# A change to a kernel

A Trainium2 kernel in Tile. Each change is traced through the code before it is run; then its result is given, and at the end why.

## The inputs

From the reference program:

~~~python
kernel_name = 'mk_macaron_d1_jaxref_r4_6a38c8'
~~~

The reference program's inputs, by name, type and shape:

~~~text
L0_attn_resid: float32 [2, 1024, 1024]
L0_attn_Wq: float32 [1024, 1024]
L0_attn_Wk: float32 [1024, 256]
L0_attn_Wv: float32 [1024, 256]
L0_attn_Wo: float32 [1024, 1024]
L0_ffn_gate_w: float32 [8, 1024]
L0_ffn_base_w: float32 [1024, 1024]
L0_ffn_base_b: float32 [1024]
L0_ffn_lora_A: float32 [8, 16, 1024]
L0_ffn_lora_B: float32 [8, 1024, 16]
~~~

## The kernel

This version passes the check below.

~~~python
from collections import deque
from contextlib import ExitStack
import concourse.bass as bass
import concourse.tile as tile
from concourse import bass_isa, mybir
from concourse.masks import make_identity
from concourse._compat import with_exitstack
FP = mybir.dt.float32
FPR = mybir.dt.float32r
HP = mybir.dt.float16
I32 = mybir.dt.int32
AF = mybir.ActivationFunctionType
ALU = mybir.AluOpType
AX = mybir.AxisListType
B, T, D = 2, 1024, 1024
NH, NKV, DH, GRP = 32, 8, 32, 4
E, R = 8, 16
P = 128
KB = D // P
NT = B * T // P
TPB = T // P
EPS = 1e-5
XS = 1024.0
MROW = 32768.0
NEG = 57344.0
LN_PSHIFT = 9.704060527839234
LOOK = 3
SKEW = 3
AHEAD = 5
SB, LB = 3, 2
PATTERNS = [
    ("aaapaaaapa", "pdpdpdpdpd"),
    ("aapaaaapaa", "pdppdpdpdp"),
    ("dadapdadad", "pdpdpdpdpd"),
]
@with_exitstack
def kernel_body(
    ctx: ExitStack,
    tc: tile.TileContext,
    x_in: bass.AP,
    wb_in: bass.AP,
    a_in: bass.AP,
    g_in: bass.AP,
    lb_in: bass.AP,
    bias_in: bass.AP,
    wq_in: bass.AP,
    wk_in: bass.AP,
    wv_in: bass.AP,
    wo_in: bass.AP,
    cos_in: bass.AP,
    sin_in: bass.AP,
    out: bass.AP,
):
    nc = tc.nc
    xf = x_in.rearrange("b t d -> (b t) d")
    of = out.rearrange("b t d -> (b t) d")
    const = ctx.enter_context(tc.tile_pool(name="const", bufs=1))
    wres = ctx.enter_context(tc.tile_pool(name="wres", bufs=1))
    small = ctx.enter_context(tc.tile_pool(name="small", bufs=SB))
    xp = ctx.enter_context(tc.tile_pool(name="xp", bufs=5))
    fpool = ctx.enter_context(tc.tile_pool(name="f32", bufs=2))
    hlp = ctx.enter_context(tc.tile_pool(name="hl", bufs=2))
    tp = ctx.enter_context(tc.tile_pool(name="tp", bufs=4))
    dram = ctx.enter_context(tc.tile_pool(name="dram", bufs=1, space=bass.MemoryType.DRAM))
    p_dense = ctx.enter_context(tc.tile_pool(name="p_dense", bufs=2, space=bass.MemoryType.PSUM))
    p_misc = ctx.enter_context(tc.tile_pool(name="p_misc", bufs=1, space=bass.MemoryType.PSUM))
    wsp = ctx.enter_context(tc.tile_pool(name="ws", bufs=3))
    rp = ctx.enter_context(tc.tile_pool(name="rp", bufs=1))
    stat = ctx.enter_context(tc.tile_pool(name="stat", bufs=1))
    p_s1 = ctx.enter_context(tc.tile_pool(name="p_s1", bufs=2, space=bass.MemoryType.PSUM))
    p_s2 = ctx.enter_context(tc.tile_pool(name="p_s2", bufs=2, space=bass.MemoryType.PSUM))
    p_av = ctx.enter_context(tc.tile_pool(name="p_av", bufs=1, space=bass.MemoryType.PSUM))
    ktp = ctx.enter_context(tc.tile_pool(name="kt", bufs=TPB + 1))
    vp = ctx.enter_context(tc.tile_pool(name="va", bufs=TPB + 1))
    ident = const.tile([P, P], FP)
    make_identity(nc, ident)
    negid = const.tile([P, P], HP)
    nc.gpsimd.tensor_scalar(negid, ident, NEG, 0.0, ALU.mult, ALU.add)
    cmask = const.tile([P, P], HP)
    nc.gpsimd.memset(cmask, 0.0)
    nc.gpsimd.affine_select(
        out=cmask, in_=cmask, compare_op=ALU.is_ge, fill=-NEG, base=0,
        pattern=[[-1, P]], channel_multiplier=1,
    )
    tri = const.tile([P, E, E], FP)
    nc.gpsimd.memset(tri, 1.0)
    nc.gpsimd.affine_select(
        out=tri, in_=tri, compare_op=ALU.is_gt, fill=0.0, base=0,
        pattern=[[1, E], [-1, E]], channel_multiplier=0,
    )
    mhalf = const.tile([P, 1], FP)
    nc.gpsimd.memset(mhalf, -0.5)
    half = const.tile([P, 1], FP)
    nc.gpsimd.memset(half, 0.5)
    pshift = const.tile([P, 1], FP)
    nc.gpsimd.memset(pshift, LN_PSHIFT)
    cosT = const.tile([P, TPB, DH // 2], FP)
    sinT = const.tile([P, TPB, DH], FP)
    bb = const.tile([P, D], FP)
    qst = [stat.tile([P, NH, P], HP, name=f"qst{j}") for j in range(2)]
    kst = stat.tile([P, NKV, P], HP)
    nc.gpsimd.memset(kst[:, :, 3 * DH : 3 * DH + 2], -MROW)
    nc.gpsimd.memset(kst[:, :, 3 * DH + 2 :], 0.0)
    xts, Ts = {}, {}
    pinned = [True]
    def pin(ins):
        if pinned[0]:
            tc.keep_in_program_order(ins)
    def load_x(t):
        xt = xp.tile([P, D], FP, name="xt")
        pin(nc.sync.dma_start(out=xt, in_=xf[bass.ts(t, P), :]))
        xts[t] = xt
    load_x(0)
    wb = wres.tile([P, 2, 2, KB, 512], HP)
    ag = wres.tile([P, 2, KB, P + E], HP)
    lbh = wres.tile([P, D], FPR)
    lbl = wres.tile([P, D], FPR)
    wstr = dram.tile([5, 2, P, 2, KB // 2, 512], HP)
    HK = KB // 2
    S, INV = {}, {}
    stream = deque()
    stage_ctx = ExitStack()
    stg = stage_ctx.enter_context(tc.tile_pool(name="stg", bufs=1))
    def piece(slot, srcs, h, eng):
        if slot is None:
            st = wsp.tile([P, HK, 512], FP, name="ws")
        elif slot >= 3:
            st = qst[slot - 3].rearrange("p h c -> p (h c)").bitcast(FP)
            st = st.rearrange("p (k n) -> p k n", n=512)
        else:
            st = stg.tile([P, HK, 512], FP, name=f"st{slot}")
        c = 0
        for src in srcs:
            n = src.shape[1]
            ins = eng.dma_start(
                out=st[:, :, c : c + n],
                in_=src[h * (D // 2) : (h + 1) * (D // 2), :].rearrange("(k p) n -> p k n", p=P),
            )
            pin(ins)
            c += n
        return st
    def pow2(aps, junk, name):
        am = small.tile([P, 2], FP, name="am")
        for j, (ap, jk) in enumerate(zip(aps, junk)):
            nc.scalar.activation(jk, ap, AF.Square, accum_out=am[:, j : j + 1])
        sq = small.tile([P, 1], FP, name="sq")
        nc.gpsimd.tensor_tensor(sq, am[:, 0:1], am[:, 1:2], ALU.add)
        ar = small.tile([P, 1], FP, name="ar")
        nc.gpsimd.partition_all_reduce(ar, sq, P, bass_isa.ReduceOp.max)
        nc.gpsimd.tensor_scalar(ar, ar, 2.0**-120, 2.0**120, ALU.max, ALU.min)
        nc.gpsimd.tensor_tensor(ar, ar, half, ALU.pow)
        e = small.tile([P, 1], FP, name="e")
        nc.vector.tensor_scalar(e.bitcast(I32), ar.bitcast(I32), 0x7F800000, None, ALU.bitwise_and)
        tag = "_".join(map(str, name))
        s = const.tile([P, 1], FP, name="s_" + tag)
        nc.vector.reciprocal(s, e)
        nc.vector.tensor_scalar(s, s, 16384.0, None, ALU.mult)
        inv = const.tile([P, 1], FP, name="i_" + tag)
        nc.gpsimd.tensor_scalar(inv, e, 1.0 / 16384.0, 0.0, ALU.mult, ALU.add)
        S[name], INV[name] = s, inv
    def split(hi, lo, src, s, k):
        if k % 4 == 3:
            nc.gpsimd.tensor_scalar(hi, src, s, 0.0, ALU.mult, ALU.add)
        else:
            nc.scalar.activation(hi, src, AF.Copy, scale=s)
        nc.vector.scalar_tensor_tensor(lo, src, s, hi, ALU.mult, ALU.subtract)
    def prep_base(n, sts):
        pow2(sts, [wb[:, n, 0, h * HK : (h + 1) * HK, :] for h in range(2)], ("b", n))
        for k in range(KB):
            split(wb[:, n, 0, k, :], wb[:, n, 1, k, :], sts[k // HK][:, k % HK, :], S["b", n], k)
        u = const.tile([P, 1], FP, name=f"uf{n}")
        nc.gpsimd.tensor_scalar(u, INV["b", n], 0.5 / XS, 0.0, ALU.mult, ALU.add)
        S["uf", n] = u
    def prep_gate(sts):
        pow2(sts, [ag[:, 0, h * HK : (h + 1) * HK, :] for h in range(2)], ("a",))
        for h in range(2):
            k = slice(h * HK, (h + 1) * HK)
            split(ag[:, 0, k], ag[:, 1, k], sts[h], S["a",], 0)
        cg = const.tile([P, 1], FP)
        nc.gpsimd.tensor_scalar(cg, INV["a",], 1.0 / XS, 0.0, ALU.mult, ALU.add)
        inva2 = const.tile([P, 1], FP)
        nc.gpsimd.tensor_scalar(inva2, INV["a",], 2.0, 0.0, ALU.mult, ALU.add)
        S["cg"], S["inva2"] = cg, inva2
    def prep_lora(st):
        for n in range(2):
            c = bass.ts(n, 512)
            nc.scalar.activation(lbh[:, c], st[:, c], AF.Copy, scale=S["b", n])
            nc.vector.scalar_tensor_tensor(
                lbl[:, c], st[:, c], S["b", n], lbh[:, c].bitcast(FP), ALU.mult, ALU.subtract
            )
        nc.scalar.mul(bb, bb, 0.5)
    KV = [wk_in, wv_in]
    CHUNKS = {
        2: (KV, [(("k",), 0, 256), (("v",), 256, 512)]),
        0: ([wq_in[:, 0:512]], [(("q", 0), 0, 512)]),
        1: ([wq_in[:, 512:1024]], [(("q", 1), 0, 512)]),
        3: ([wo_in[:, 0:512]], [(("o", 0), 0, 512)]),
        4: ([wo_in[:, 512:1024]], [(("o", 1), 0, 512)]),
    }
    staged, written = {}, set()
    def stage(ci, h, slot, eng):
        staged[ci, h] = piece(slot, CHUNKS[ci][0], h, eng)
    def prep_stream(ci, after, keep):
        parts = CHUNKS[ci][1]
        sts = [staged.pop((ci, h)) for h in range(2)]
        sps = []
        for h in range(2):
            sps.append(wsp.tile([P, 2, HK, 512], HP, name="ws"))
            if h == 0:
                for name, c0, c1 in parts:
                    pow2([st[:, :, c0:c1] for st in sts], [sps[0][:, j, :, c0:c1] for j in range(2)], name)
                    yield
            sp = sps[h]
            for k in range(HK):
                for name, c0, c1 in parts:
                    split(sp[:, 0, k, c0:c1], sp[:, 1, k, c0:c1], sts[h][:, k, c0:c1], S[name], k)
                yield
            nc.scalar.dma_start(out=wstr[ci, h], in_=sp)
            if keep:
                stream.append((ci, sp))
            if after[h]:
                stage(*after[h], nc.sync)
            yield True
    def prep_rest():
        yield from prep_stream(3, [(2, 1, 0), (0, 0, 1)], False)
        yield from prep_stream(4, [(0, 1, 2), None], False)
        yield from prep_stream(2, [None, (1, 0, 0)], True)
        for j in range(2):
            nc.gpsimd.memset(qst[j][:, :, 3 * DH :], 0.0)
        yield from prep_stream(0, [(1, 1, 1), None], True)
        yield from prep_stream(1, [None, None], True)
    def scales():
        for n in range(2):
            c = const.tile([P, 1], FP, name=f"cs{n}")
            nc.vector.scalar_tensor_tensor(
                c, INV["q", n], 2.0**26 / (DH**0.5), INV["k",], ALU.mult, ALU.mult
            )
            S["cs", n] = c
            u = const.tile([P, 1], FP, name=f"uo{n}")
            nc.vector.scalar_tensor_tensor(
                u, INV["v",], 1024.0, INV["o", n], ALU.mult, ALU.mult
            )
            S["uo", n] = u
    class Split:
        def __init__(self, n):
            self.hl = hlp.tile([P, 2 * D], HP, name="hl")
            self.tt = tp.tile([P, 2 * KB, P], HP, name="tt")
            self.n, self.done = n, 0
        def add(self, src, act=False):
            w, i = D // self.n, self.done
            src = src[:, i * w : (i + 1) * w]
            hi = self.hl[:, 2 * i * w : (2 * i + 1) * w]
            if act:
                nc.scalar.copy(hi, src)
            else:
                nc.gpsimd.tensor_scalar(hi, src, 1.0, 0.0, ALU.mult, ALU.add)
            nc.vector.tensor_tensor(self.hl[:, (2 * i + 1) * w : (2 * i + 2) * w], src, hi, ALU.subtract)
            m = 2 * KB // self.n
            pin(
                nc.sync.dma_start_transpose(
                    out=self.tt[:, i * m : (i + 1) * m, :], in_=self.hl[:, 2 * i * w : (2 * i + 2) * w]
                )
            )
            self.done += 1
        def high(self, k):
            m = KB // self.n
            return self.tt[:, k // m * 2 * m + k % m, :]
        def low(self, k):
            m = KB // self.n
            return self.tt[:, k // m * 2 * m + m + k % m, :]
    def layernorm(xt, act=False, n=1):
        st = small.tile([P, 2, 6], FP, name="bst")
        for c in range(2):
            nc.vector.bn_stats(st[:, c, :], xt[:, bass.ts(c, 512)])
        mv = small.tile([P, 2], FP, name="mv")
        nc.vector.bn_aggr(mv, st.rearrange("p a b -> p (a b)"))
        ve = small.tile([P, 1], FP, name="ve")
        nc.gpsimd.tensor_scalar(ve, mv[:, 1:2], EPS, None, ALU.add)
        r = small.tile([P, 1], FP, name="r")
        nc.gpsimd.tensor_tensor(r, ve, mhalf, ALU.pow)
        n1 = small.tile([P, 1], FP, name="n1")
        nc.vector.scalar_tensor_tensor(n1, ve, r, r, ALU.mult, ALU.mult)
        nc.vector.tensor_scalar(n1, n1, -0.5 * XS, 1.5 * XS, ALU.mult, ALU.add)
        rs = small.tile([P, 1], FP, name="rs")
        nc.vector.tensor_tensor(rs, n1, r, ALU.mult)
        nb = small.tile([P, 1], FP, name="nb")
        nc.vector.scalar_tensor_tensor(nb, mv[:, 0:1], -1.0, rs, ALU.mult, ALU.mult)
        xn = fpool.tile([P, D], FP, name="xn")
        sp = Split(n)
        for i in range(n):
            c = bass.ts(i, D // n)
            nc.scalar.activation(xn[:, c], xt[:, c], AF.Identity, bias=nb, scale=rs)
            sp.add(xn, act)
        return sp
    def dense(ps, tt, wsel, n=512, last=True):
        for k in range(KB):
            wh, wl = wsel(k)
            th, tl = tt.high(k), tt.low(k)
            nc.tensor.matmul(ps, lhsT=th, rhs=wh, start=(k == 0), stop=False)
            nc.tensor.matmul(ps, lhsT=th, rhs=wl, start=False, stop=False)
            nc.tensor.matmul(ps, lhsT=tl, rhs=wh, start=False, stop=(last and k == KB - 1))
            if k % 2 == 1:
                yield
    def prefetch(ci):
        halves = ((ci, 0), (ci, 1)) if ci is not None else ((3, 0), (4, 0), (3, 1))
        for ci, h in halves:
            w = wsp.tile([P, 2, HK, 512], HP, name="ws")
            nc.sync.dma_start(out=w, in_=wstr[ci, h])
            stream.append((ci, w))
    order = deque()
    def dense_streamed(ps, tt, ci):
        halves = []
        for h in range(2):
            c, w = stream.popleft()
            assert c == ci
            halves.append(w)
        def wsel(k):
            w = halves[k // (KB // 2)]
            return w[:, 0, k % (KB // 2), :], w[:, 1, k % (KB // 2), :]
        yield from dense(ps, tt, wsel)
        if order:
            prefetch(order.popleft())
    def ffn(xt, tt, done):
        psa = p_misc.tile([P, 512], FP, name="misc")
        yield from dense(psa[:, 0 : P + E], tt, lambda k: (ag[:, 0, k, :], ag[:, 1, k, :]))
        nc.gpsimd.tensor_tensor(xt, xt, bb, ALU.add)
        lg = small.tile([P, E], FP, name="lg")
        nc.scalar.activation(lg, psa[:, P : P + E], AF.Copy, scale=S["cg"])
        nv = small.tile([P, 1], FP, name="nv")
        nc.vector.tensor_reduce(nv, lg, AX.X, ALU.max, negate=True)
        ex = small.tile([P, E], FP, name="ex")
        nc.scalar.activation(ex, lg, AF.Exp, bias=nv)
        fe = lg.unsqueeze(1).to_broadcast([P, E, E])
        ee = lg.unsqueeze(2).to_broadcast([P, E, E])
        lw = small.tile([P, E, R], FP, name="lw", bufs=1)
        gt, eq = lw[:, :, 0:E], lw[:, :, E : 2 * E]
        nc.vector.tensor_tensor(gt, fe, ee, ALU.is_gt)
        nc.vector.tensor_tensor(eq, fe, ee, ALU.is_equal)
        nc.vector.tensor_tensor(eq, eq, tri, ALU.mult)
        nc.vector.tensor_tensor(gt, gt, eq, ALU.add)
        rk = small.tile([P, E], FP, name="rk")
        nc.vector.tensor_reduce(rk, gt, AX.X, ALU.add)
        nc.vector.scalar_tensor_tensor(ex, rk, 1.5, ex, ALU.is_lt, ALU.mult)
        sm = small.tile([P, 1], FP, name="sm")
        nc.vector.tensor_reduce(sm, ex, AX.X, ALU.add)
        nc.vector.reciprocal(sm, sm)
        nc.vector.tensor_scalar(ex, ex, sm, S["inva2"], ALU.mult, ALU.mult)
        nc.vector.tensor_tensor(
            lw, psa[:, 0:P].rearrange("p (e r) -> p e r", r=R),
            ex.unsqueeze(2).to_broadcast([P, E, R]), ALU.mult,
        )
        yield True
        psb = [None, None]
        lh = ll = None
        for n in range(2):
            ps = p_dense.tile([P, 512], FP, name="pd")
            psb[n] = ps
            yield from dense(
                ps, tt, lambda k: (wb[:, n, 0, k, :], wb[:, n, 1, k, :]), last=False
            )
            if n == 0:
                pst = p_misc.tile([P, 512], FP, name="misc")
                nc.tensor.transpose(pst[:, 0:P], lw.rearrange("p e r -> p (e r)"), ident)
                lh = small.tile([P, P], FPR, name="lh", bufs=LB)
                ll = small.tile([P, P], FPR, name="ll", bufs=LB)
                nc.scalar.copy(lh, pst[:, 0:P])
                nc.vector.tensor_tensor(ll, pst[:, 0:P], lh.bitcast(FP), ALU.subtract)
                yield
            c = bass.ts(n, 512)
            nc.tensor.matmul(ps, lhsT=lh, rhs=lbh[:, c], start=False, stop=False)
            nc.tensor.matmul(ps, lhsT=lh, rhs=lbl[:, c], start=False, stop=False)
            nc.tensor.matmul(ps, lhsT=ll, rhs=lbh[:, c], start=False, stop=True)
            nc.vector.scalar_tensor_tensor(xt[:, c], ps, S["uf", n], xt[:, c], ALU.mult, ALU.add)
            done(n)
            if n == 0:
                yield True
    def stage_a1(t):
        tt = layernorm(xts[t], t < 2)
        yield
        def done(n):
            if n == 1:
                Ts["x2", t] = layernorm(xts[t])
        yield from ffn(xts[t], tt, done)
        yield True
    def rope(ps, n, nh, i):
        qs = rp.tile([P, 16, DH], FP, name="qs")[:, 0:nh, :]
        nc.scalar.activation(qs, ps.rearrange("p (h d) -> p h d", d=DH), AF.Copy, scale=2.0**-23)
        t1 = rp.tile([P, 16, DH], FP, name="t1")[:, 0:nh, :]
        t2 = rp.tile([P, 16, DH], FP, name="t2")[:, 0:nh, :]
        H = DH // 2
        nc.vector.tensor_tensor(
            t1.rearrange("p h (a d) -> p (h a) d", a=2),
            qs.rearrange("p h (a d) -> p (h a) d", a=2),
            cosT[:, i, :].unsqueeze(1).to_broadcast([P, 2 * nh, H]), ALU.mult,
        )
        nc.gpsimd.tensor_tensor(
            t2[:, :, 0:H], qs[:, :, H:DH],
            sinT[:, i, 0:H].unsqueeze(1).to_broadcast([P, nh, H]), ALU.mult,
        )
        nc.gpsimd.tensor_tensor(
            t2[:, :, H:DH], qs[:, :, 0:H],
            sinT[:, i, H:DH].unsqueeze(1).to_broadcast([P, nh, H]), ALU.mult,
        )
        nc.vector.tensor_tensor(t1, t1, t2, ALU.add)
        return t1
    KT, VA, QS, CTX, CT = {}, {}, {}, {}, {}
    def kv_out(t, ps):
        i = t % TPB
        k1 = rope(ps[:, 0:256], 256, NKV, i)
        v32 = rp.tile([P, 16, DH], FP, name="qs")[:, 0:NKV, :]
        nc.scalar.activation(
            v32, ps[:, 256:512].rearrange("p (g d) -> p g d", d=DH), AF.Copy, scale=2.0**-20
        )
        va = vp.tile([P, NKV, 2 * DH + 1], HP, name="va")
        nc.gpsimd.memset(va[:, :, DH : DH + 1], 1.0)
        nc.scalar.copy(va[:, :, 0:DH], v32)
        nc.vector.tensor_tensor(va[:, :, DH + 1 :], v32, va[:, :, 0:DH], ALU.subtract)
        VA[t] = va
        ks = kst
        nc.scalar.copy(ks[:, :, 0:DH], k1)
        nc.vector.tensor_tensor(ks[:, :, DH : 2 * DH], k1, ks[:, :, 0:DH], ALU.subtract)
        nc.vector.tensor_copy(ks[:, :, 2 * DH : 3 * DH], ks[:, :, 0:DH])
        kt = ktp.tile([P, NKV, P], HP, name="kt")
        nc.sync.dma_start_transpose(out=kt, in_=ks.rearrange("p g c -> p (g c)"))
        KT[t] = kt
    def q_out(t, n, ps):
        qs = QS[t] = qst[t % 2]
        q1 = rope(ps, 512, 16, t % TPB)
        h = slice(n * 16, n * 16 + 16)
        nc.scalar.copy(qs[:, h, 0:DH], q1)
        nc.vector.tensor_tensor(qs[:, h, 2 * DH : 3 * DH], q1, qs[:, h, 0:DH], ALU.subtract)
        nc.vector.tensor_copy(qs[:, h, DH : 2 * DH], qs[:, h, 0:DH])
        ready[t] = n + 1
    def stage_a2(t):
        tt = Ts.pop(("x2", t))
        for ci in (2, 0, 1):
            ps = p_dense.tile([P, 512], FP, name="pd")
            yield from dense_streamed(ps, tt, ci)
            if ci == 2:
                kv_out(t, ps)
            else:
                q_out(t, ci, ps)
            yield True
    def first_a2(ts):
        tts = [Ts.pop(("x2", t)) for t in ts]
        for ci in (2, 0, 1):
            pss = [p_dense.tile([P, 512], FP, name="pd") for t in ts]
            for h in range(2):
                c, w = stream.popleft()
                assert c == ci
                for tt, ps in zip(tts, pss):
                    for k in range(HK):
                        kk = h * HK + k
                        th, tl = tt.high(kk), tt.low(kk)
                        nc.tensor.matmul(ps, lhsT=th, rhs=w[:, 0, k, :], start=(kk == 0), stop=False)
                        nc.tensor.matmul(ps, lhsT=th, rhs=w[:, 1, k, :], start=False, stop=False)
                        nc.tensor.matmul(ps, lhsT=tl, rhs=w[:, 0, k, :], start=False, stop=(kk == KB - 1))
                yield
            for t, ps in zip(ts, pss):
                if ci == 2:
                    kv_out(t, ps)
                else:
                    q_out(t, ci, ps)
    def qt_load(t, g):
        q = qtp.tile([P, GRP, P], HP, name="qt")
        nc.sync.dma_start_transpose(
            out=q, in_=QS[t][:, g * GRP : (g + 1) * GRP, :].rearrange("p h c -> p (h c)")
        )
        return q
    def unit_s1(t, g):
        b0 = t - t % TPB
        L = t - b0 + 1
        q = Ts.pop(("q1", (t, g)))
        mx = small.tile([P, TPB, GRP], FP, name="mx")
        for j in range(L):
            ps = p_s1.tile([P, GRP, P], FP, name="s1")
            diag = j == L - 1
            for h in range(GRP):
                nc.tensor.matmul(
                    ps[:, h, :], lhsT=q[0 : 3 * DH, h, :], rhs=KT[b0 + j][0 : 3 * DH, g, :],
                    start=(not diag or h == 0), stop=not diag,
                )
            if diag:
                nc.tensor.matmul(
                    ps, lhsT=negid, rhs=cmask.unsqueeze(1).to_broadcast([P, GRP, P]),
                    start=False, stop=True,
                )
            nc.vector.tensor_reduce(mx[:, j, :], ps, AX.X, ALU.max)
            yield
        if L > 1:
            m = small.tile([P, GRP], FP, name="m4")
            nc.vector.tensor_reduce(m, mx[:, 0:L, :].rearrange("p j h -> p h j"), AX.X, ALU.max)
        else:
            m = mx[:, 0, :]
        hs = slice(g * GRP, (g + 1) * GRP)
        mh = QS[t][:, hs, 3 * DH]
        ml = QS[t][:, hs, 3 * DH + 1]
        nc.vector.tensor_scalar(mh, m, 1.0 / MROW, None, ALU.mult)
        nc.vector.scalar_tensor_tensor(ml, m, 1.0 / MROW, mh, ALU.mult, ALU.subtract)
        Ts["q2", t, g] = qt_load(t, g)
    pend = deque()
    ready = {}
    slots = [0]
    avt = [None]
    def av_step():
        t, g, j, L, ph, pl = pend.popleft()
        if j == 0:
            avt[0] = p_av.tile([P, GRP, P], FP, name="av")
        av = avt[0]
        b0 = t - t % TPB
        va = VA[b0 + j]
        for h in range(GRP):
            nc.tensor.matmul(
                av[:, h, 0 : DH + 1], lhsT=pl[:, h, :], rhs=va[:, g, 0 : DH + 1],
                start=(j == 0 and h == 0), stop=False, skip_group_check=True,
            )
            nc.tensor.matmul(
                av[:, h, 0 : 2 * DH + 1], lhsT=ph[:, h, :], rhs=va[:, g, :],
                start=False, stop=(j == L - 1), skip_group_check=True,
            )
        if j == L - 1:
            o = pp.tile([P, GRP, 2 * DH + 1], FP, name="o", bufs=2)
            nc.scalar.copy(o, av[:, :, 0 : 2 * DH + 1])
            rc = small.tile([P, GRP], FP, name="rc")
            nc.vector.reciprocal(rc, o[:, :, DH])
            if t not in CTX:
                CTX[t] = fpool.tile([P, D], FP, name="xn")
            o2 = pp.tile([P, GRP, DH], FP, name="o2", bufs=1)
            nc.vector.tensor_tensor(o2, o[:, :, 0:DH], o[:, :, DH + 1 :], ALU.add)
            nc.vector.tensor_tensor(
                CTX[t][:, g * P : (g + 1) * P].rearrange("p (h d) -> p h d", d=DH),
                o2, rc.unsqueeze(2).to_broadcast([P, GRP, DH]), ALU.mult,
            )
            n = 4 if t == NT - 1 else 1
            if t not in CT:
                CT[t] = Split(n)
            while (CT[t].done + 1) * NKV <= (g + 1) * n:
                CT[t].add(CTX[t])
    def engines(t, g, j):
        i = t % TPB
        hi, lo = PATTERNS[0 if i < 4 else 1 if i < TPB - 1 or g < 5 else 2]
        n = slots[0] % 10
        return hi[n], lo[n]
    s2_ins = []
    def behind(g):
        while True:
            if len(s2_ins) > AHEAD:
                with tc.issue_after(s2_ins[-1 - AHEAD]):
                    v = next(g, 0)
            else:
                v = next(g, 0)
            if v == 0:
                return
            yield v
    def unit_s2(t, g):
        b0 = t - t % TPB
        L = t - b0 + 1
        q = Ts.pop(("q2", t, g))
        cs = S["cs", g // 4]
        for j in range(L):
            ps = p_s2.tile([P, GRP, P], FP, name="s2")
            ins = nc.tensor.matmul(
                ps.rearrange("p h k -> p (h k)"), lhsT=KT[b0 + j][:, g, :],
                rhs=q.rearrange("p h k -> p (h k)"), start=True, stop=True,
            )
            s2_ins.append(ins.ins)
            p32 = pp.tile([P, GRP, P], FP, name="p32", bufs=3)
            nc.scalar.activation(p32, ps, AF.Exp, bias=pshift, scale=cs)
            if j == L - 1:
                nc.gpsimd.affine_select(
                    out=p32, in_=p32, compare_op=ALU.is_ge, fill=0.0, base=0,
                    pattern=[[0, GRP], [1, P]], channel_multiplier=-1,
                )
            ph = pp.tile([P, GRP, P], HP, name="ph", bufs=4)
            pl = pp.tile([P, GRP, P], HP, name="pl", bufs=4)
            ph_eng, pl_eng = engines(t, g, j)
            if ph_eng == "a":
                nc.scalar.copy(ph, p32)
            elif ph_eng == "p":
                nc.gpsimd.tensor_scalar(ph, p32, 1.0, 0.0, ALU.mult, ALU.add)
            else:
                nc.vector.tensor_copy(ph, p32)
            eng = nc.gpsimd if pl_eng == "p" else nc.vector
            slots[0] += 1
            eng.tensor_tensor(pl, p32, ph, ALU.subtract)
            pend.append((t, g, j, L, ph, pl))
            while len(pend) > SKEW:
                av_step()
            yield
    def stage_c1(t):
        while t not in CT or CT[t].done < CT[t].n:
            av_step()
        tt = CT.pop(t)
        CTX.pop(t)
        xt = xts[t]
        for n in range(2):
            ps = p_dense.tile([P, 512], FP, name="pd")
            yield from dense_streamed(ps, tt, 3 + n)
            c = bass.ts(n, 512)
            nc.vector.scalar_tensor_tensor(xt[:, c], ps, S["uo", n], xt[:, c], ALU.mult, ALU.add)
            if n == 0:
                yield True
        Ts["x3", t] = layernorm(xt)
        yield True
    def last_c1():
        t = NT - 1
        xt, tt = xts[t], CT[t]
        ws = {}
        for ci, h in ((3, 0), (4, 0), (3, 1)):
            c, ws[ci, h] = stream.popleft()
        pss = [p_dense.tile([P, 512], FP, name="pd") for _ in range(2)]
        def part(n, k):
            w = ws[3 + n, k // HK]
            for a, b in ((tt.high, 0), (tt.high, 1), (tt.low, 0)):
                ins = nc.tensor.matmul(
                    pss[n], lhsT=a(k), rhs=w[:, b, k % HK, :],
                    start=(k == 0 and a == tt.high and b == 0),
                    stop=(k == KB - 1 and a == tt.low),
                )
            return ins
        for n in range(2):
            for k in range(HK):
                part(n, k)
                yield
            if n == 0:
                w = ws[4, 1] = wsp.tile([P, 2, HK, 512], HP, name="ws")
                nc.sync.dma_start(out=w, in_=wstr[4, 1])
        for k in range(HK, KB - 2):
            for n in range(2):
                part(n, k)
                yield
        while tt.done < tt.n:
            av_step()
        for n in range(2):
            for k in range(KB - 2, KB):
                last_c1_ins[0] = part(n, k)
            c = bass.ts(n, 512)
            nc.vector.scalar_tensor_tensor(xt[:, c], pss[n], S["uo", n], xt[:, c], ALU.mult, ALU.add)
        Ts["x3", t] = layernorm(xt, True, 4)
    last_c1_ins = [None]
    def stage_c2(t):
        xt = xts[t]
        def done(n):
            if t == NT - 1:
                c = bass.ts(n, 512)
                nc.sync.dma_start(out=of[bass.ts(t, P), c], in_=xt[:, c])
            elif n == 1:
                nc.sync.dma_start(out=of[bass.ts(t, P), :], in_=xt)
        yield from ffn(xt, Ts.pop(("x3", t)), done)
        xts.pop(t)
        if t + 5 < NT:
            load_x(t + 5)
        yield True
    def roundrobin(gens):
        gens = list(gens)
        while gens:
            for g in list(gens):
                try:
                    next(g)
                    yield
                except StopIteration:
                    gens.remove(g)
    agst = wsp.tile([P, 2, HK, P + E], FP, name="ws", padded_shape=[P, 2, HK, 256])
    for h in range(2):
        for src, c in ((a_in, slice(0, P)), (g_in, slice(P, P + E))):
            pin(
                nc.sync.dma_start(
                    out=agst[:, h, :, c],
                    in_=src[h * (D // 2) : (h + 1) * (D // 2), :].rearrange("(k p) n -> p k n", p=P),
                )
            )
    gst = [agst[:, h] for h in range(2)]
    b0 = [piece(None, [wb_in[:, 0:512]], h, nc.sync) for h in range(2)]
    load_x(1)
    a1 = [stage_a1(t) for t in range(3)]
    next(a1[0])
    prep_gate(gst)
    b1 = [piece(3 + h, [wb_in[:, 512:1024]], h, nc.sync) for h in range(2)]
    lst = xp.tile([P, D], FP, name="xt")
    pin(nc.sync.dma_start(out=lst, in_=lb_in))
    load_x(2)
    next(a1[1])
    pin(nc.sync.dma_start(out=bb, in_=bias_in.partition_broadcast(P)))
    prep_base(0, b0)
    stage(3, 0, 0, nc.scalar)
    stage(3, 1, 1, nc.scalar)
    prep_base(1, b1)
    prep_lora(lst)
    stage(4, 0, 2, nc.sync)
    stage(4, 1, 3, nc.sync)
    stage(2, 0, 4, nc.sync)
    next(a1[2])
    pin(nc.sync.dma_start(out=cosT, in_=cos_in.rearrange("(i p) d -> p i d", p=P)))
    pin(nc.sync.dma_start(out=sinT, in_=sin_in.rearrange("(i p) d -> p i d", p=P)))
    load_x(3)
    pinned[0] = False
    pr = prep_rest()
    def chunk(g):
        for end in g:
            yield
            if end:
                return
    def early():
        for t in (0, 0, 1, 1, 0, 1, 2, 2, 2):
            yield from chunk(a1[t])
    for _ in early():
        next(pr, None)
    f2 = first_a2([0, 1])
    for _ in range(3):
        while len(stream) < 2:
            next(pr)
        next(f2)
        while len(stream) < 1:
            next(pr)
        next(f2)
    for _ in f2:
        pass
    for _ in pr:
        pass
    scales()
    stage_ctx.close()
    pp = ctx.enter_context(tc.tile_pool(name="pp", bufs=2, reuse_waits="tile"))
    qtp = ctx.enter_context(tc.tile_pool(name="qt", bufs=7, reuse_waits="tile"))
    units = [(t, g) for t in range(NT) for g in range(NKV)]
    def chunks(gens, seq):
        for key in seq:
            g = gens.get(key)
            if g is None:
                continue
            for end in g:
                yield
                if end:
                    break
        for g in gens.values():
            for _ in g:
                yield
    SEQ = ["c2", "c2", "c2", "a2", "c1", "a2", "a1", "c1", "a2", "a1", "a1"]
    SEQ0 = ["c2", "c2", "c2", "a1", "a1", "a1", "a2", "c1", "a2", "c1", "a2"]
    def seq(t):
        return SEQ0 if t % TPB == 0 else SEQ
    def step_gens(t):
        gens = {}
        if 2 <= t + 1 < NT:
            gens["a2"] = stage_a2(t + 1)
        if 0 <= t - 1 < NT:
            gens["c1"] = stage_c1(t - 1)
        if t == 0:
            gens["a1"] = stage_a1(3)
            gens["a1b"] = stage_a1(4)
        elif 5 <= t + 2 < NT:
            gens["a1"] = stage_a1(t + 2)
        if 0 <= t - 2 < NT:
            gens["c2"] = stage_c2(t - 2)
        if t == NT - 1:
            gens["c2b"] = until(c2_last, 2)
        return gens
    c2_last = stage_c2(NT - 2)
    def until(g, n):
        for _ in range(n):
            for end in g:
                yield end
                if end:
                    break
    def streamed_order(t):
        if t == NT:
            return [None]
        left = {"a2": [2, 0, 1] if 2 <= t + 1 < NT else [], "c1": [3, 4] if 0 <= t - 1 < NT else []}
        return [left[k].pop(0) for k in seq(t) if left.get(k)]
    for t in range(0, NT + 1):
        order.extend(streamed_order(t))
    def qt1(u):
        if u < len(units):
            Ts["q1", units[u]] = qt_load(*units[u])
    def step(t):
        gens = step_gens(t)
        npieces = sum({"a1": 4 * 3 + 4, "a2": 15, "c1": 11, "c2": 4 * 3 + 4, "a1b": 16, "c2b": 10}[k] for k in gens)
        for k in ("a1", "a1b"):
            if k in gens:
                next(gens[k])
        dn = behind(chunks(gens, seq(t)))
        L = t % TPB + 1
        nslots = L * NKV
        done = 0
        slot = 0
        for g in range(NKV):
            u = t * NKV + g + LOOK
            s1 = unit_s1(*units[u]) if u < len(units) else iter(())
            if u + 1 < len(units) and units[u + 1][0] != t:
                while ready.get(t + 1, 0) < (1 if units[u + 1][1] < 4 else 2):
                    next(dn)
                    done += 1
            qt1(u + 1)
            for j, _ in enumerate(unit_s2(t, g)):
                next(s1, None)
                slot += 1
                if t == NT - 1 and g == NKV - 1 and j > SKEW:
                    for _ in range(3):
                        next(lc)
                while done < npieces * slot / nslots:
                    next(dn, None)
                    done += 1
            for _ in s1:
                pass
        for _ in dn:
            pass
    load_x(4)
    prefetch(order.popleft())
    qt1(0)
    for u in range(LOOK):
        qt1(u + 1)
        for _ in unit_s1(*units[u]):
            pass
    lc = last_c1()
    for t in range(NT):
        step(t)
    for _ in lc:
        pass
    with tc.issue_after(last_c1_ins[0].ins):
        for _ in c2_last:
            pass
    for _ in stage_c2(NT - 1):
        pass
_OUTS = [((2, 1024, 1024), "float32")]
def _rope_tables():
    import math
    import numpy as np
    f = np.float32
    idx = np.arange(0, DH, 2, dtype=f) / f(DH)
    freq = f(1.0 / (2.0 * math.pi)) * np.power(f(500000.0), -idx, dtype=f)
    factor, lo, hi, l0 = 32.0, 1.0, 4.0, 2048
    scaled = np.where(freq < f(lo / l0), freq / f(factor), freq)
    smooth = np.clip((f(l0) * freq - f(lo)) / f(hi - lo), f(0.0), f(1.0))
    mid = (f(1.0) - smooth) * (freq / f(factor)) + smooth * freq
    freq = np.where((freq >= f(lo / l0)) & (freq <= f(hi / l0)), mid, scaled)
    phase = (f(2.0 * math.pi) * np.arange(T, dtype=f))[:, None] * freq[None, :]
    cos, sin = np.cos(phase), np.sin(phase)
    return (
        np.ascontiguousarray(cos.astype(f)),
        np.ascontiguousarray(np.concatenate([-sin, sin], axis=-1).astype(f)),
    )
def kernel(**inputs):
    import numpy as _np
    import concourse.bacc as _bacc
    import concourse.tile as _tile
    from concourse import mybir as _mybir
    from concourse.bass_utils import run_bass_kernel_spmd as _run
    cos, sin = _rope_tables()
    lay = {
        "x": inputs["L0_attn_resid"],
        "wb": inputs["L0_ffn_base_w"].T,
        "la": inputs["L0_ffn_lora_A"].reshape(E * R, D).T,
        "gw": inputs["L0_ffn_gate_w"].T,
        "lb": inputs["L0_ffn_lora_B"].transpose(0, 2, 1).reshape(E * R, D),
        "bias": inputs["L0_ffn_base_b"],
        "wq": inputs["L0_attn_Wq"],
        "wk": inputs["L0_attn_Wk"],
        "wv": inputs["L0_attn_Wv"],
        "wo": inputs["L0_attn_Wo"],
        "cos": cos,
        "sin": sin,
    }
    nc = _bacc.Bacc("TRN2", target_bir_lowering=False, num_devices=1)
    arrays, args = {}, []
    for name, a in lay.items():
        a = _np.ascontiguousarray(a)
        arrays[f"in_{name}_dram"] = a
        args.append(nc.dram_tensor(f"in_{name}_dram", a.shape, _mybir.dt.from_np(a.dtype), kind="ExternalInput").ap())
    for i, (shape, dtype) in enumerate(_OUTS):
        dt = _mybir.dt.from_np(_np.dtype(dtype))
        args.append(nc.dram_tensor(f"out_{i}_dram", shape, dt, kind="ExternalOutput").ap())
    with _tile.TileContext(nc, schedule_with_timeline_sim=True) as tc:
        kernel_body(tc, *args)
    r = _run(nc, [arrays], core_ids=[0])
    got = tuple(r.results[0][f"out_{i}_dram"] for i in range(len(_OUTS)))
    return got[0]
~~~

## The check

Each version is built for the chip and then run in the instruction-level simulator with its race detector on. The run must end, and the outputs must be finite and agree with the reference within bounds. A version can fail by a data race, a semaphore race, a deadlock, NaN or inf, wrong values, a read of memory that it has not written, or a refusal by the build. The simulator fills memory that was never written with NaN and refuses most reads of bytes that still belong to an earlier tile. Tile gives a tile its slot at its first write; tiles of one tag take their slots in the order in which the code first writes them, while other ready work may be reordered; a deadlock over slots is found when the kernel is built.

## Change 1, to the kernel above

~~~diff
--- before.py
+++ after.py
@@ -24,14 +24,17 @@
 MROW = 32768.0
 NEG = 57344.0
 LN_PSHIFT = 9.704060527839234
+LATE = TPB
+ATT = [t for t in range(NT) if t != LATE] + [LATE]
 LOOK = 3
 SKEW = 3
 AHEAD = 5
+LOFF = 2
 SB, LB = 3, 2
 PATTERNS = [
     ("aaapaaaapa", "pdpdpdpdpd"),
     ("aapaaaapaa", "pdppdpdpdp"),
-    ("dadapdadad", "pdpdpdpdpd"),
+    ("aapaapaapa", "pdpdpdpdpd"),
 ]
 @with_exitstack
 def kernel_body(
@@ -106,9 +109,10 @@
     def pin(ins):
         if pinned[0]:
             tc.keep_in_program_order(ins)
+    late = {}
     def load_x(t):
         xt = xp.tile([P, D], FP, name="xt")
-        pin(nc.sync.dma_start(out=xt, in_=xf[bass.ts(t, P), :]))
+        pin(nc.sync.dma_start(out=xt, in_=late["x"] if t == LATE and late else xf[bass.ts(t, P), :]))
         xts[t] = xt
     load_x(0)
     wb = wres.tile([P, 2, 2, KB, 512], HP)
@@ -302,8 +306,7 @@
             if k % 2 == 1:
                 yield
     def prefetch(ci):
-        halves = ((ci, 0), (ci, 1)) if ci is not None else ((3, 0), (4, 0), (3, 1))
-        for ci, h in halves:
+        for h in range(2):
             w = wsp.tile([P, 2, HK, 512], HP, name="ws")
             nc.sync.dma_start(out=w, in_=wstr[ci, h])
             stream.append((ci, w))
@@ -380,6 +383,9 @@
         def done(n):
             if n == 1:
                 Ts["x2", t] = layernorm(xts[t])
+                if t == LATE:
+                    late["x"] = dram.tile([P, D], FP, name="xlate")
+                    nc.sync.dma_start(out=late["x"], in_=xts.pop(t))
         yield from ffn(xts[t], tt, done)
         yield True
     def rope(ps, n, nh, i):
@@ -431,6 +437,9 @@
         nc.vector.tensor_tensor(qs[:, h, 2 * DH : 3 * DH], q1, qs[:, h, 0:DH], ALU.subtract)
         nc.vector.tensor_copy(qs[:, h, DH : 2 * DH], qs[:, h, 0:DH])
         ready[t] = n + 1
+        if t == LATE and n == 1:
+            late["q"] = dram.tile([P, NH, P], HP, name="qlate")
+            nc.sync.dma_start(out=late["q"], in_=qs)
     def stage_a2(t):
         tt = Ts.pop(("x2", t))
         for ci in (2, 0, 1):
@@ -472,19 +481,29 @@
         L = t - b0 + 1
         q = Ts.pop(("q1", (t, g)))
         mx = small.tile([P, TPB, GRP], FP, name="mx")
-        for j in range(L):
+        for j in reversed(range(L)):
             ps = p_s1.tile([P, GRP, P], FP, name="s1")
             diag = j == L - 1
+            off = diag and L > LOFF
+            pem = diag and not off
             for h in range(GRP):
                 nc.tensor.matmul(
                     ps[:, h, :], lhsT=q[0 : 3 * DH, h, :], rhs=KT[b0 + j][0 : 3 * DH, g, :],
-                    start=(not diag or h == 0), stop=not diag,
+                    start=(not pem or h == 0), stop=not pem,
                 )
-            if diag:
+            if pem:
                 nc.tensor.matmul(
                     ps, lhsT=negid, rhs=cmask.unsqueeze(1).to_broadcast([P, GRP, P]),
                     start=False, stop=True,
                 )
+            if off:
+                sm = pp.tile([P, GRP, P], FP, name="sm", bufs=1)
+                nc.scalar.copy(sm, ps)
+                nc.gpsimd.affine_select(
+                    out=sm, in_=sm, compare_op=ALU.is_ge, fill=-3.0e38, base=0,
+                    pattern=[[0, GRP], [-1, P]], channel_multiplier=1,
+                )
+                ps = sm
             nc.vector.tensor_reduce(mx[:, j, :], ps, AX.X, ALU.max)
             yield
         if L > 1:
@@ -531,16 +550,14 @@
                 CTX[t][:, g * P : (g + 1) * P].rearrange("p (h d) -> p h d", d=DH),
                 o2, rc.unsqueeze(2).to_broadcast([P, GRP, DH]), ALU.mult,
             )
-            n = 4 if t == NT - 1 else 1
-            if t not in CT:
-                CT[t] = Split(n)
-            while (CT[t].done + 1) * NKV <= (g + 1) * n:
+            if g == NKV - 1:
+                CT[t] = Split(1)
                 CT[t].add(CTX[t])
     def engines(t, g, j):
         i = t % TPB
-        hi, lo = PATTERNS[0 if i < 4 else 1 if i < TPB - 1 or g < 5 else 2]
-        n = slots[0] % 10
-        return hi[n], lo[n]
+        hi, lo = PATTERNS[0 if i < 4 else 1 if i < 6 else 2]
+        n = slots[0]
+        return hi[n % len(hi)], lo[n % len(lo)]
     s2_ins = []
     def behind(g):
         while True:
@@ -588,7 +605,7 @@
                 av_step()
             yield
     def stage_c1(t):
-        while t not in CT or CT[t].done < CT[t].n:
+        while t not in CT:
             av_step()
         tt = CT.pop(t)
         CTX.pop(t)
@@ -602,54 +619,19 @@
                 yield True
         Ts["x3", t] = layernorm(xt)
         yield True
-    def last_c1():
-        t = NT - 1
-        xt, tt = xts[t], CT[t]
-        ws = {}
-        for ci, h in ((3, 0), (4, 0), (3, 1)):
-            c, ws[ci, h] = stream.popleft()
-        pss = [p_dense.tile([P, 512], FP, name="pd") for _ in range(2)]
-        def part(n, k):
-            w = ws[3 + n, k // HK]
-            for a, b in ((tt.high, 0), (tt.high, 1), (tt.low, 0)):
-                ins = nc.tensor.matmul(
-                    pss[n], lhsT=a(k), rhs=w[:, b, k % HK, :],
-                    start=(k == 0 and a == tt.high and b == 0),
-                    stop=(k == KB - 1 and a == tt.low),
-                )
-            return ins
-        for n in range(2):
-            for k in range(HK):
-                part(n, k)
-                yield
-            if n == 0:
-                w = ws[4, 1] = wsp.tile([P, 2, HK, 512], HP, name="ws")
-                nc.sync.dma_start(out=w, in_=wstr[4, 1])
-        for k in range(HK, KB - 2):
-            for n in range(2):
-                part(n, k)
-                yield
-        while tt.done < tt.n:
-            av_step()
-        for n in range(2):
-            for k in range(KB - 2, KB):
-                last_c1_ins[0] = part(n, k)
-            c = bass.ts(n, 512)
-            nc.vector.scalar_tensor_tensor(xt[:, c], pss[n], S["uo", n], xt[:, c], ALU.mult, ALU.add)
-        Ts["x3", t] = layernorm(xt, True, 4)
-    last_c1_ins = [None]
     def stage_c2(t):
         xt = xts[t]
         def done(n):
-            if t == NT - 1:
+            if t == LATE:
                 c = bass.ts(n, 512)
                 nc.sync.dma_start(out=of[bass.ts(t, P), c], in_=xt[:, c])
             elif n == 1:
                 nc.sync.dma_start(out=of[bass.ts(t, P), :], in_=xt)
         yield from ffn(xt, Ts.pop(("x3", t)), done)
         xts.pop(t)
-        if t + 5 < NT:
-            load_x(t + 5)
+        for u in {LATE - 1: (t + 5, t + 6), NT - 5: (LATE,), LATE: ()}.get(t, (t + 5,)):
+            if u < NT:
+                load_x(u)
         yield True
     def roundrobin(gens):
         gens = list(gens)
@@ -720,82 +702,107 @@
     scales()
     stage_ctx.close()
     pp = ctx.enter_context(tc.tile_pool(name="pp", bufs=2, reuse_waits="tile"))
-    qtp = ctx.enter_context(tc.tile_pool(name="qt", bufs=7, reuse_waits="tile"))
-    units = [(t, g) for t in range(NT) for g in range(NKV)]
-    def chunks(gens, seq):
-        for key in seq:
-            g = gens.get(key)
-            if g is None:
-                continue
-            for end in g:
+    qtp = ctx.enter_context(tc.tile_pool(name="qt", bufs=5, reuse_waits="tile"))
+    units = [(t, g) for t in ATT for g in range(NKV)]
+    gens = {}
+    def flush(_):
+        while pend:
+            av_step()
+        yield True
+    STAGES = {"a1": stage_a1, "a2": stage_a2, "c1": stage_c1, "c2": stage_c2, "av": flush}
+    SIZE = {"a1": 5.3, "a2": 5, "c1": 5.5, "c2": 5.3, "av": 0}
+    def chunks(p):
+        for key in p:
+            if key not in gens:
+                gens[key] = STAGES[key[0]](key[1])
+            for end in gens[key]:
                 yield
                 if end:
                     break
-        for g in gens.values():
-            for _ in g:
-                yield
-    SEQ = ["c2", "c2", "c2", "a2", "c1", "a2", "a1", "c1", "a2", "a1", "a1"]
-    SEQ0 = ["c2", "c2", "c2", "a1", "a1", "a1", "a2", "c1", "a2", "c1", "a2"]
-    def seq(t):
-        return SEQ0 if t % TPB == 0 else SEQ
-    def step_gens(t):
-        gens = {}
-        if 2 <= t + 1 < NT:
-            gens["a2"] = stage_a2(t + 1)
-        if 0 <= t - 1 < NT:
-            gens["c1"] = stage_c1(t - 1)
-        if t == 0:
-            gens["a1"] = stage_a1(3)
-            gens["a1b"] = stage_a1(4)
-        elif 5 <= t + 2 < NT:
-            gens["a1"] = stage_a1(t + 2)
-        if 0 <= t - 2 < NT:
-            gens["c2"] = stage_c2(t - 2)
-        if t == NT - 1:
-            gens["c2b"] = until(c2_last, 2)
-        return gens
-    c2_last = stage_c2(NT - 2)
-    def until(g, n):
-        for _ in range(n):
-            for end in g:
-                yield end
-                if end:
-                    break
-    def streamed_order(t):
-        if t == NT:
-            return [None]
-        left = {"a2": [2, 0, 1] if 2 <= t + 1 < NT else [], "c1": [3, 4] if 0 <= t - 1 < NT else []}
-        return [left[k].pop(0) for k in seq(t) if left.get(k)]
-    for t in range(0, NT + 1):
-        order.extend(streamed_order(t))
+    NORMAL = "c2 c2 c2 a2 c1 a2 a1 c1 a2 a1 a1"
+    SEQS = {
+        2: "a2 c2 c2 c2 c1 c1 a2 a2",
+        LATE: "c2 c2 c2 av a1 a2 a1 c1 a2 c1 a2 a1",
+        LATE + 1: "c2 c2 a2 a2 a1 a2 a1 a1",
+        LATE + 2: "c2- c1 a2 a2 a1 c1 a2 a1 a1",
+        NT - 2: "c2 c2 a2 c1 a2 c1 a2",
+        NT - 1: "c2- c2 c1 c2 c1 c2",
+    }
+    def plan(s):
+        if s == 0:
+            return [("a1", 3)] * 3 + [("a1", 4)] * 3
+        if s == NT:
+            return (
+                [("c2", NT - 2)] * 2 + [("av", s)] + [("c1", NT - 1)] * 2
+                + [("c2", NT - 2)] + [("c1", LATE)] * 2
+                + [("c2", NT - 1)] * 3 + [("c2", LATE)] * 3
+            )
+        tile = {
+            "a2": s + 1 if 2 <= s + 1 < NT else None,
+            "a1": s + 2 if 5 <= s + 2 < NT else None,
+            "c1": s - 1 if s - 1 != LATE else None,
+            "c2": s - 2 if s >= 2 else None,
+            "c2-": s - 3,
+            "av": s,
+        }
+        return [(k[:2], tile[k]) for k in SEQS.get(s, NORMAL).split() if tile[k] is not None]
+    plans = [plan(s) for s in range(NT + 1)]
+    for p in plans:
+        left = {}
+        for k, t in p:
+            if k in ("a2", "c1"):
+                order.append(left.setdefault((k, t), [2, 0, 1] if k == "a2" else [3, 4]).pop(0))
     def qt1(u):
         if u < len(units):
             Ts["q1", units[u]] = qt_load(*units[u])
-    def step(t):
-        gens = step_gens(t)
-        npieces = sum({"a1": 4 * 3 + 4, "a2": 15, "c1": 11, "c2": 4 * 3 + 4, "a1b": 16, "c2b": 10}[k] for k in gens)
-        for k in ("a1", "a1b"):
-            if k in gens:
-                next(gens[k])
-        dn = behind(chunks(gens, seq(t)))
-        L = t % TPB + 1
-        nslots = L * NKV
+    def look(u):
+        qt1(u + 1)
+        return unit_s1(*units[u]) if u < len(units) else iter(())
+    def step(s):
+        p = plans[s]
+        for k, t in p:
+            if k == "a1" and t in xts and (k, t) not in gens:
+                gens[k, t] = stage_a1(t)
+                next(gens[k, t])
+        npieces = sum(SIZE[k] for k, _ in p)
+        dn = behind(chunks(p))
+        if s == LATE:
+            t = ATT[s]
+            while ready.get(t, 0) < 1:
+                next(dn)
+            u = s * NKV
+            qt1(u)
+            for i in range(LOOK):
+                for _ in look(u + i):
+                    next(dn, None)
+                    next(dn, None)
+            for _ in dn:
+                pass
+            return
+        t = s if s < NT else LATE
+        pos = ATT.index(t) * NKV
+        if s == NT:
+            npieces = 8
+        nslots = (t % TPB + 1) * NKV
         done = 0
         slot = 0
         for g in range(NKV):
-            u = t * NKV + g + LOOK
-            s1 = unit_s1(*units[u]) if u < len(units) else iter(())
-            if u + 1 < len(units) and units[u + 1][0] != t:
-                while ready.get(t + 1, 0) < (1 if units[u + 1][1] < 4 else 2):
-                    next(dn)
-                    done += 1
-            qt1(u + 1)
-            for j, _ in enumerate(unit_s2(t, g)):
+            u = pos + g + LOOK
+            if s == NT - 1 and g == 3:
+                QS[LATE] = qst[LATE % 2]
+                nc.sync.dma_start(out=QS[LATE], in_=late["q"])
+            s1 = iter(())
+            if s != LATE - 1 or g < NKV - LOOK:
+                if u + 1 < len(units) and units[u + 1][0] != t and s != LATE - 1 and s < NT - 1:
+                    while ready.get(units[u + 1][0], 0) < (1 if units[u + 1][1] < 4 else 2):
+                        next(dn)
+                        done += 1
+                if s != LATE - 1 or g < NKV - LOOK - 1:
+                    qt1(u + 1)
+                s1 = unit_s1(*units[u]) if u < len(units) else iter(())
+            for _ in unit_s2(t, g):
                 next(s1, None)
                 slot += 1
-                if t == NT - 1 and g == NKV - 1 and j > SKEW:
-                    for _ in range(3):
-                        next(lc)
                 while done < npieces * slot / nslots:
                     next(dn, None)
                     done += 1
@@ -807,19 +814,10 @@
     prefetch(order.popleft())
     qt1(0)
     for u in range(LOOK):
-        qt1(u + 1)
-        for _ in unit_s1(*units[u]):
+        for _ in look(u):
             pass
-    lc = last_c1()
-    for t in range(NT):
-        step(t)
-    for _ in lc:
-        pass
-    with tc.issue_after(last_c1_ins[0].ins):
-        for _ in c2_last:
-            pass
-    for _ in stage_c2(NT - 1):
-        pass
+    for s in range(NT + 1):
+        step(s)
 _OUTS = [((2, 1024, 1024), "float32")]
 def _rope_tables():
     import math
~~~

### Trace

1. The hunks, in order.
- Constants: `LATE = 8`, `ATT = [0..7, 9..15, 8]`, `LOFF = 2`; the third pattern becomes "aapaapaapa".
- `load_x(8)` can read a DRAM tile `late["x"]`. `prefetch` always fetches two halves (tag `ws`, 3 slots).
- `stage_a1(8)` saves its x and pops it. `q_out(8, 1)` saves `qst[0]` to `qlate`.
- `unit_s1`: j runs reversed. For L > 2 the diagonal goes through a new SBUF tile `sm` (pool `pp`, 1 slot) and `affine_select`.
- `av_step`: `Split(1)` only at g = 7. `engines` uses new thresholds. `last_c1` is gone.
- `stage_c2`: a load table decides which x comes next.
- `qtp` goes from 7 slots to 5. New `plan`, `chunks` and `step`; the run is steps 0..16.

2. Space. `pp` held o 2×1056 (1040 padded to 32 bytes), o2 512, p32 3×2048, ph and pl 8×1024: 16960 bytes per partition. `sm` adds 4·128·4 = 2048. `qt` tiles are 1024 bytes each, so two fewer give back 2048. 16960 + 7168 = 24128 before, 19008 + 5120 = 24128 after. PSUM tags do not change: 2+1+2+2+1 = 8 banks.

3. Do five `qt` slots suffice? At unit g the live tiles are q2 of g, g+1, g+2 and q1 of g+3; `qt1(u + 1)` adds q1 of g+4, making five. `Ts["q2", t, g] = qt_load(t, g)` for g+3 comes after the maxima, which need every matmul reading q1 of g+3, so that slot is free. The next q1 comes after `unit_s2` of g has released q2 of g. Step 8 ends with q2 of units 64, 65, 66 and q1 of 67: four. No slot wait points at later code.

4. The new diagonal. With `off`, `pem` is false, so each head has start and stop true in one bank. The Trainium skill says a `first_mm` clears bits over the bank, not data; each head is one matmul with nothing accumulated after it, so the earlier heads' data stands. `nc.scalar.copy(sm, ps)` reads PSUM on ScalarE, which is allowed, and GpSimd touches only the SBUF tile `sm`.
The output partition is the query (lhsT = q) and the free index the key. `pattern=[[0, GRP], [-1, P]], channel_multiplier=1` keeps p − k ≥ 0, the same sense as `cmask`. The fill -3.0e38 is finite in fp32, and key k = p always survives, so the maximum is a real score. For L = 1 or 2 the old PE mask remains, with start only at h = 0. Reversal changes only which `mx[:, j, :]` is written first; all L are written before the reduce.

5. x tiles, five slots. c2(3) in step 5 loads x8 with `late` still empty, hence from `xf`. In step 6, a1(8) reaches `done(1)`: layernorm, store, pop. ffn holds xt as an argument and does nothing after `done(1)`.
Loads then: c2(4)→9, c2(5)→10, c2(6)→11, giving live 7, 9, 10, 11. c2(7)→12, 13 in step 10: live 9..13, five. c2(9)→14, c2(10)→15, c2(11)→8 again in step 13: live 12, 13, 14, 15, 8, five. The second x8 reads `late["x"]`, written through Tile in step 6. Every x is present before use: a1(12) is not prestarted in step 10 because 12 is not in `xts`, but `chunks` creates it after `c2-` has run `load_x(12)`.

6. Chunk counts. ffn yields True after the gate and after n = 0, and the stage yields True at the end: three chunks for a1 and c2. a2 has three, c1 two. Step 9 gives c2(7) two, step 10 the third. Step 14 gives c2(12) two, step 15 the third, then three to c2(13) and two to c1(14). Step 16: c2(14) three, c1(15) two, c1(8) two, c2(15) three, c2(8) three. c1(9) is in step 10, c2(9) in step 11. All sixteen tiles are written to `of`.

7. Can the `ws` stream disagree with `assert c == ci`? `order` is built from the same `plans` that `chunks` walks, popping [2, 0, 1] or [3, 4] per key. The first entry is a2(2)'s 2, matching the initial prefetch. At the last c1 the order is empty, and `if order:` skips. Two halves are fetched only after two are consumed, within three slots.

8. Q buffers. Step 7's a2(8) fills `qst[0]` (t = 6 is finished). No (8, g) unit is loaded there: `qt1` runs for g < 4, `s1` for g < 5, ending at unit 63. The save includes columns 96 and 97 left from t = 6, initialised but stale.
Does that harm? S1 reads only rows `0 : 3 * DH`, and mh, ml are rewritten for each g before its q2 load. a2(10) overwrites `qst[0]` in step 9, after the save in program order, a tracked write-after-read. The restore comes in step 15 at g = 3; the last `qt_load` of t = 14 was issued in step 14. `qt1` of (8, 0) comes at g = 4, after it.

9. Readiness. Step 8 advances `dn` until `ready[9]` is 1; units (9, 0..2) and q1 of (9, 3) need heads 0..15 only. By (9, 4), in step 9, all of `dn` is drained. Steps 9 to 14 wait on `units[u + 1][0]`, which is s+1, made by a2(s+1) in the same step, so bare `next(dn)` does not exhaust.

10. K and V tiles, nine slots. 0..8 are resident in step 7. KT[9] in step 8 takes a slot released by the finished t = 7 units. The last three av entries of t = 7 are flushed by `("av", 8)` before a2(9). 9..15 use seven of the eight freed slots, so tile 8 survives to step 16.

11. `tt`, four slots. Step 2: x2(3), x2(4), x3(0), CT(1), four; x3(1) is written after c1(1)'s matmuls have released CT(1). Step 8: x2(9), a1(10), CT(7), with x3(7) replacing CT(7). Step 10: x2(11), a1(12), CT(9)→x3(9), with x3(7) gone. Step 14: x3(12), x2(15), CT(13)→x3(13). Step 16: x3(14), CT(15), CT(8), three. None exceeds four.

12. Other short tags. `lw` has one slot, written in an ffn's first chunk and read in its second. A second ffn's gate between those would deadlock. In every sequence, including `c2 c2 … a1` in step 9 and step 16, a started ffn reaches chunk 2 before another gate. `lh`/`ll` with two slots: c2(7) keeps one across step 9 while a1(11) takes the other and finishes; the third chunk of c2(7) precedes a1(12). `ph`/`pl`: pend never exceeds 4. CTX(8) starts after CTX(15) is split, leaving one `xn` slot for layernorm.

13. Removed `last_c1`: its odd three-half prefetch, its `Split(4)` and the `while CT[t].done` waits go together. `stage_c1` now waits only on `t not in CT`, and CT exists only after `add` has been traced. In step 16 `av` flushes all entries before c1(15) and c1(8). No reader of the removed names is left.

14. Weighing. No certain fault was found. The riskiest new access is the reload of `qst[0]` and x8 from DRAM. It closes on `nc.sync.dma_start(out=QS[LATE], in_=late["q"])` standing after every t = 14 read and before `qt1` of (8, 0), with the tile dependencies tracked. The tight `qt`, `tt` and x counts are met exactly. The forecast is that the version passes.

Verdict before the run: it passes the check (chance of passing: 84 in 100).

### Result

The version passed the check.

## Why change 1 passed

A near version deadlocked:

~~~text
DeadlockException: Deadlock detected!
Tile xt_13823 (needed by I-13824, InstDMACopy from kernel.py::115) is waiting for a slot of tag 'xt' (without tag= or offset=, a tile's tag is its name) of pool 'xp' (bufs=5); all of that tag's slots are held by xt_10873, xt_12329, xt_13821, xt_5513, xt_8909.
Tile lw_13213 (needed by I-13214, InstTensorTensor from kernel.py::340) is waiting for a slot of tag 'lw' (without tag= or offset=, a tile's tag is its name) of pool 'small' (bufs=1); all of that tag's slots are held by lw_12866.
[cut]
~~~

From that version to this one:

~~~diff
--- before.py
+++ after.py
@@ -35,5 +35,5 @@
     ("aaapaaaapa", "pdpdpdpdpd"),
     ("aapaaaapaa", "pdppdpdpdp"),
-    ("dadapdadad", "pdpdpdpdpd"),
+    ("aapaapaapa", "pdpdpdpdpd"),
 ]
 @with_exitstack
@@ -556,7 +556,7 @@
     def engines(t, g, j):
         i = t % TPB
-        hi, lo = PATTERNS[0 if i < 4 else 1 if i < TPB - 1 or g < 5 else 2]
-        n = slots[0] % 10
-        return hi[n], lo[n]
+        hi, lo = PATTERNS[0 if i < 4 else 1 if i < 6 else 2]
+        n = slots[0]
+        return hi[n % len(hi)], lo[n % len(lo)]
     s2_ins = []
     def behind(g):
@@ -723,7 +723,7 @@
     SEQS = {
         2: "a2 c2 c2 c2 c1 c1 a2 a2",
-        LATE: "c2 c2 c2 av a1 a2 c1 a2 c1 a2 a1 a1",
-        LATE + 1: "c2 a2 a2 a1 a2 a1 a1",
-        LATE + 2: "c2- c2- a2 c1 a2 a1 c1 a2 a1 a1",
+        LATE: "c2 c2 c2 av a1 a2 a1 c1 a2 c1 a2 a1",
+        LATE + 1: "c2 c2 a2 a2 a1 a2 a1 a1",
+        LATE + 2: "c2- c1 a2 a2 a1 c1 a2 a1 a1",
         NT - 2: "c2 c2 a2 c1 a2 c1 a2",
         NT - 1: "c2- c2 c1 c2 c1 c2",
@@ -783,5 +783,5 @@
         pos = ATT.index(t) * NKV
         if s == NT:
-            npieces = 16
+            npieces = 8
         nslots = (t % TPB + 1) * NKV
         done = 0
~~~

The place most easily broken is the one-slot tile `lw`. An ffn writes it in its first chunk and reads it in its second, at `nc.tensor.transpose(pst[:, 0:P], lw.rearrange("p e r -> p (e r)"), ident)`. No other ffn's gate may be traced between the two.

The line that keeps this is the plan for `LATE + 1`, "c2 c2 a2 a2 a1 a2 a1 a1". In step 9 c2(7) gets its first two chunks before a1(11) opens its gate. The third follows in step 10 through the single `c2-`.

The near version had "c2 a2 a2 a1 a2 a1 a1". c2(7) stopped after its gate with `lw` held, and the write of a1(11)'s own `lw` was traced next. The message prints this: `lw_13213` waits and `lw_12866` holds the only slot. By the code, the cycle closes through the one-slot PSUM tag `misc`: the transpose that frees the older `lw` writes `pst`, a `misc` tile first written after a1(11)'s `psa` of the same tag, and that `psa` is freed only after the multiply that fills the newer `lw`. The printed part of the message does not show the `misc` wait. `xt_13823` is likely x13, loaded at the end of c2(7) beside x12 (`xt_13821`), and waits for x7's slot. The message names the tags but not the tiles' stages, and it is cut.

The one slot of tag `lw` comes from the code (`bufs=1`) and the message. Tile found the cycle while building, so nothing reached a chip.

The trace in hindsight. Step 12 decided it: it states that a second gate between the write and the read of `lw` would deadlock, names `c2 c2 … a1` in step 9 as the safe order, and that is exactly where the near version differs. Step 6's chunk counts support it (two chunks of c2(7) in step 9, one in step 10). Step 14 names the reload of `qst[0]` and x8 as the riskiest access, though the near version failed on `lw`. The pass settles the slot counts for `qt`, `tt` and `xt` and the order of save and restore in the simulator. It settles nothing about the chip, which was not run.

To carry over. When a change reorders interleaved generator stages that share a one-slot tile, walk each step's plan and check that a stage which has written the tile reaches its last read before another stage's write of that tag is traced.
